# A change to a kernel

A Trainium2 kernel in raw Bass. Each change is traced through the code before it is run; then its result is given, and at the end why.

## The inputs

From the reference program:

~~~python
kernel_name = 'mk_adaln_d1_jaxref_r8_7fcaa9'
~~~

The reference program's inputs, by name, type and shape:

~~~text
L0_attn_x: float32 [8, 256, 256]
L0_attn_W_qkv: float32 [8192, 256]
L0_attn_W_z: float32 [4096, 256]
L0_attn_W_b: float32 [32, 256]
L0_attn_W_a: float32 [32, 256]
L0_attn_conv_w: float32 [8192, 4]
L0_attn_dt_bias: float32 [32]
L0_attn_A_log: float32 [32]
L0_attn_norm_w: float32 [128]
L0_attn_W_out: float32 [256, 4096]
L0_ffn_w_gate: float32 [256, 1024]
L0_ffn_w_up: float32 [256, 1024]
L0_ffn_w_down: float32 [1024, 256]
L0_c: float32 [8, 256]
L0_wmod: float32 [256, 1536]
~~~

## The kernel

This version passes the check below. Parts that the changes do not touch are left out, as marked.

~~~python
from contextlib import ExitStack
import concourse.bass as bass
from concourse import mybir
ALU = mybir.AluOpType
ACT = mybir.ActivationFunctionType
AXX = mybir.AxisListType.X
F32 = mybir.dt.float32
F16 = mybir.dt.float16
P = 128
B, T, C = 8, 256, 256
NK, PV = 16, 2
NV = NK * PV
# ... lines 13 to 15 left out
BG = 2
NB = B // BG
TL = BG * T // P
# ... lines 19 to 28 left out
def adaln_deltanet_ffn(nc, x, wqkv, wz, wout, nw, wba, dtb, alog, wgate, wup, wdown, cT, wmod, out):
    with ExitStack() as ctx:
# ... lines 31 to 117 left out
        osc = sb("osc", [P, 4, TL, PV])
# ... lines 119 to 133 left out
        f_c3 = sb("f_c3", [P, FF // 4], F16)
# ... lines 135 to 140 stand in the diff
            return S[name]
# ... lines 142 to 149 left out
        def _(sp):
            sp.dma_start(cT_sb[:], cT).then_inc(sig("setup_dma"), 16)
            sp.dma_start(wmod_sb[:], wmod).then_inc(sig("setup_dma"), 16)
            sp.dma_start(rows[0:1, 0:NV], dtb).then_inc(sig("setup_dma"), 16)
            sp.dma_start(rows[0:1, NV:2 * NV], alog).then_inc(sig("setup_dma"), 16)
# ... lines 155 to 171 stand in the diff
                with sp.Fori(0, NK - 1) as kh:
                    load_qkv(bp * NK + kh + 1, kh + 1)
                    load_zo(bp * NK + kh, kh)
                load_zo(bp * NK + (NK - 1), NK - 1)
# ... lines 176 to 181 stand in the diff
                n[0] += 1
# ... lines 183 to 229 left out
                gp.tensor_tensor(rstd[:], ve[:], mhalf[:, 0:TL], ALU.pow).then_inc(sig("ln_rstd"), 1)
# ... lines 231 to 267 stand in the diff
                decay_and_squares(bp * NK)
                with pool.Fori(bp * NK, bp * NK + NK - 1) as j:
                    head(j, j + 1)
                head(bp * NK + (NK - 1), None)
                layernorm_rstd(bp * 2 + 1)
        @block.tensor
        def _(pe):
# ... lines 275 to 299 left out
            def transpose_h(n):
                pe.wait_ge(sig("xn_ready"), n * TL + TL)
                for k in range(CK):
                    for t in range(TL):
# ... lines 304 to 310 stand in the diff
                                start=(k == 0), stop=(k == CK - 1))
# ... lines 312 to 318 left out
                    ins = m(bank_y[g][:], zero16[:, 0:P], zero16[:])
# ... lines 320 to 327 stand in the diff
                    m(grid(bank_p[g][:]), ident16[:], neg16[:].unsqueeze(1).broadcast_to([P, GU, P]),
                      start=False).then_inc(sig("decay_ps"), 1)
            def project(J, i):
                if i == 0:
                    pe.wait_ge(sig("wq_dma"), J * 16 + 16)
# ... lines 333 to 339 stand in the diff
                ins.then_inc(sig("proj_ps"), 1)
# ... lines 341 to 347 stand in the diff
                        ins = m(bank_p[i][:, c * 256:c * 256 + 256], hT[:, k, t * P:t * P + P], wz_sb[:, k, :],
# ... lines 349 to 362 stand in the diff
                ins.then_inc(sig("kt_ps"), 1)
                for p_, bk in enumerate((bank_a[1], bank_b[1])):
                    for t in range(TL):
                        ins = nc.tensor.transpose(bk[:, t * P:t * P + P], ccf[:, 2 + p_, t * P:t * P + P], ident[:])
                    ins.then_inc(sig("vt_ps"), 1)
# ... lines 368 to 372 left out
                for t in range(TL):
# ... lines 374 to 387 stand in the diff
                        ins = m(bank_a[g][:, i * P:i * P + P], units(f_hi, g)[:, i, :], ident16[:])
                    ins.then_inc(sig("f_ps"), 1)
                if J is not None:
                    decay(J, j)
                for l in range(6):
                    for g in range(BG):
                        c0 = j * 12 + 2 * l + g
                        if l == 0:
                            pe.wait_ge(sig("x1_ready"), j * 2 + g + 1)
                        else:
                            pe.wait_ge(sig("x_ready"), c0 - 1)
                        for i in range(GU):
                            ins = m(bank_a[g][:, i * P:i * P + P], units(f_hi, g)[:, i, :], units(inv, g)[:, i, :])
                        ins.then_inc(sig("y_ps"), 1)
                    if J is not None and l < 4:
# ... lines 403 to 407 left out
                    for g in range(BG):
                        c0 = j * 12 + 2 * l + g
# ... lines 410 to 416 stand in the diff
                        for i in range(GU):
                            ins = m(bank_b[g][:, i * P:i * P + P], units(ym, g)[:, i, :], units(invT, g)[:, i, :])
                        ins.then_inc(sig("xt_ps"), 1)
                        for i in range(GU):
                            ins = m(bank_a[g][:, i * P:i * P + P], units(invT, g)[:, i, :], units(ym, g)[:, i, :])
                        ins.then_inc(sig("x_ps"), 1)
                for g in range(BG):
                    pe.wait_ge(sig("x_ready"), j * 12 + 11 + g)
                    for i in range(GU):
                        o_ = bank_a[g][:, i * P:i * P + P]
                        xi = units(inv, g)[:, i, :]
                        m(o_, units(a_hi, g)[:, i, :], xi, stop=False)
                        m(o_, units(a_lo, g)[:, i, :], xi, start=False, stop=False)
                        ins = m(o_, ident16[:], xi, start=False)
                    ins.then_inc(sig("h_ps"), 1)
                for g in range(BG):
                    pe.wait_ge(sig("xt_ready"), j * 12 + 11 + g)
                    pe.wait_ge(sig("h_ready"), j * 2 + g + 1)
                    for i in range(GU):
                        ins = m(bank_b[g][:, i * P:i * P + P], units(ym, g)[:, i, :], units(invT, g)[:, i, :])
                    ins.then_inc(sig("t_ps"), 1)
                for g in range(BG):
                    pe.wait_ge(sig("t_ready"), j * 2 + g + 1)
                    for p_ in range(PV):
                        ins = m(bank_a[g][:, p_ * P:p_ * P + P], tt[:, GU * g + p_, :], v[:, CH * g, p_, :])
# ... lines 442 to 453 stand in the diff
                    pe.wait_ge(sig("s_ready"), j * 2 + g + 1)
                    t1 = (CH * g + 1) * P
# ... lines 456 to 462 stand in the diff
                for g in range(BG):
                    pe.wait_ge(sig("u1_ready"), j * 2 + g + 1)
                    for p_ in range(PV):
# ... lines 466 to 479 stand in the diff
                                start=False, stop=False)
                ins.then_inc(sig("y_sum"), 1)
            def ffn(bp):
# ... lines 483 to 491 stand in the diff
                                ins = m(bk[hf][:], hT[:, k, t * P:t * P + P], w_[:, k, hf * 512:hf * 512 + 512],
                                        start=(k == 0), stop=(k == CK - 1))
                    ins.then_inc(sig("gu_ps"), 1)
                    pe.wait_ge(sig("f_s_ready"), n_ * 4 + 4)
                    for hf in range(2):
                        for i in range(4):
                            c_ = (hf * 4 + i) * P
# ... lines 499 to 506 stand in the diff
            with pe.Fori(0, NB) as bp:
                pe.wait_ge(sig("gates_ready"), 2 * B)
                pe.wait_ge(sig("dtb_ready"), 1)
# ... lines 510 to 518 stand in the diff
                    project(bp * NK, i)
                with pe.Fori(bp * NK, bp * NK + NK - 1) as j:
                    head(j, j + 1)
                head(bp * NK + (NK - 1), None)
# ... lines 523 to 525 left out
        def _(act):
# ... lines 527 to 534 left out
            A(dtb_b[:], bank[2][:, 0:NV], ACT.Copy).then_inc(sig("dtb_ready"), 1)
# ... lines 536 to 542 stand in the diff
                          bias=modc[:, k * 6 + which, g:g + 1]).then_inc(sig("hT_ready"), 1)
            def beta_decay(bp):
                act.wait_ge(sig("ba_neg"), bp * 2 + 2)
                A(ba_t[:, 0], ba_t[:, 1], ACT.Exp).then_inc(sig("ba_exp"), 1)
                A(ba_t[:, 2], ba[:, :, 0:NV], ACT.Exp, scale=-1.0).then_inc(sig("ba_exp"), 1)
# ... lines 548 to 591 stand in the diff
                for l in range(6):
                    if J is not None and l < 4:
# ... lines 594 to 596 left out
                    for g in range(BG):
                        c0 = j * 12 + 2 * l + g
                        act.wait_ge(sig("x_ps"), c0 + 1)
# ... lines 600 to 635 stand in the diff
                    act.wait_ge(sig("goT_ps"), j * 2 + g + 1)
                    act.wait_ge(sig("oss_ready"), j * 2 + g + 1)
                    A(units(goT, g), grid(bank_a[g][:]), ACT.Copy).then_inc(sig("goT_ready"), 1)
            def ffn(bp):
# ... lines 640 to 654 stand in the diff
                h_rows(bp * 2, 0)
                beta_decay(bp)
                decay_exp(bp * NK)
                for i in range(4):
                    tap_last(bp * NK, i)
                with act.Fori(bp * NK, bp * NK + NK - 1) as j:
                    head(j, j + 1)
# ... lines 662 to 668 stand in the diff
            dve.wait_ge(sig("same_ps"), 1)
# ... lines 670 to 710 left out
            def layernorm(n, src, bp, x2_count):
# ... lines 712 to 728 stand in the diff
            def beta_decay(bp):
# ... lines 730 to 753 left out
                V.tensor_tensor(cols[:, BSUF], cols[:, BSUF], cols[:, BETA], ALU.mult).then_inc(sig("cols_ready"), 1)
# ... lines 755 to 766 stand in the diff
                                    gc[:, GU * g:GU * g + GU].unsqueeze(2).broadcast_to([P, GU, P]),
                                    ALU.mult).then_inc(sig("g_le_ready"), 1)
            def conv(J, i):
                src = bank_p[i % 2][:].rearrange("p (g t) -> p g t", g=BG)
# ... lines 771 to 777 stand in the diff
                dve.wait_ge(sig("z_tanh"), j * 2 + i + 1)
                V.scalar_tensor_tensor(zg[:, 2 * i:2 * i + 2].rearrange("p t v d -> p (t v d)"),
# ... lines 780 to 821 stand in the diff
                    V.tensor_tensor(units(inv, g), grid(bank_a[g][:]), mask[:, 0, :].unsqueeze(1).broadcast_to([P, GU, P]),
                                    ALU.mult).then_inc(sig("x1_ready"), 1)
# ... lines 824 to 830 stand in the diff
                        c0 = j * 12 + 2 * l + g
                        dve.wait_ge(sig("y_ps"), c0 + 1)
# ... lines 833 to 835 left out
                    if J is not None and l < 4:
                        conv(J, l)
# ... lines 838 to 847 stand in the diff
                    dve.wait_ge(sig("u0_ready"), j * 2 + g + 1)
                    V.tensor_tensor(us[:, g], u0[:, g],
# ... lines 850 to 874 stand in the diff
                                               ALU.mult, ALU.mult).then_inc(sig("go_ready"), 1)
            def residual(bp):
                for g in range(BG):
                    gx = gates[:, bass.ds(bp * BG + g, 1), 0].rearrange("p a c -> p (a c)")
# ... lines 879 to 886 stand in the diff
                    V.tensor_tensor(x2[:, t], x2[:, t], xs[:, t], ALU.add).then_inc(sig("x2_ready"), 1)
            def ffn(bp):
                for t in range(TL):
                    n_ = bp * TL + t
                    for hf in range(2):
                        dve.wait_ge(sig("f_tanh"), n_ * 2 + hf + 1)
                        fs = f_th[:, hf * 512:hf * 512 + 512]
# ... lines 894 to 903 stand in the diff
# ... lines 904 to 906 left out
                    dve.wait_ge(sig("f_cmp"), n_ * 3 + 3)
# ... lines 908 to 915 left out
                    dve.wait_ge(sig("f_part"), n_ * 4 + 4)
                    V.tensor_tensor(w[:, 1, 0], w[:, 0, 0], c03, ALU.add).then_inc(sig("f_wins"), 1)
                    V.tensor_tensor(w[:, 1, 1], w[:, 0, 1], c01, ALU.subtract).then_inc(sig("f_wins"), 1)
# ... lines 919 to 935 stand in the diff
                beta_decay(bp)
                decay_rhs(bp * NK, 0)
                for i in range(4):
                    conv(bp * NK, i)
                with dve.Fori(0, NK - 1) as kh:
                    head(bp * NK + kh, bp * NK + kh + 1, kh)
                head(bp * NK + (NK - 1), None, NK - 1)
# ... lines 943 to 946 left out
def kernel(**inputs):
# ... lines 948 to 951 left out
    qd = NK * P
# ... lines 953 to 956 left out
    for h in range(NK):
# ... lines 958 to 964 left out
    arrays = {
        "x": a["attn_x"].reshape(B * T, C),
        "wqkv": np.stack(heads),
        "wz": np.stack([rows128(a["attn_W_z"][h * PV * P:(h + 1) * PV * P].T) for h in range(NK)]),
        "wout": np.ascontiguousarray(a["attn_W_out"].T.reshape(NK, PV, P, C).transpose(0, 2, 1, 3)),
# ... lines 970 to 986 left out
~~~

## The check

Each version is built for the chip and then run in the instruction-level simulator with its race detector on. The run must end, and the outputs must be finite and agree with the reference within bounds. A version can fail by a data race, a semaphore race, a deadlock, NaN or inf, wrong values, a read of memory that it has not written, or a refusal by the build. The simulator fills memory that was never written with NaN and refuses most reads of bytes that still belong to an earlier tile.

## Change 1, to the kernel above

~~~diff
--- before.py
+++ after.py
@@ -135,6 +135,13 @@
         f_w = sb("f_w", [P, 2, 4, FF // 4], F16)
         yo = sb("yo", [P, C])
         S = {}
+        FREE = ("a_ready", "ahi_ready", "alo_ready", "ck_ready", "conv_step", "decay_beta", "decay_ps",
+            "down_ps", "f_h_ready", "f_ready", "f_sT_ps", "f_silu", "goT_ready", "go_ready",
+            "hT_ready", "h_ps", "kt_ps", "o0_ps", "o0_ready", "o1_ps", "o1_ready",
+            "osc_ready", "osq_ready", "out_dma", "pt_ready", "q_copied", "qs_ps", "qs_ready",
+            "r_ready", "rn_ready", "s_ps", "sq_ready", "ss_ps", "t_ps", "u0_ps",
+            "u1_ps", "us_ready", "vt_ps", "wo_ready", "x2_ready", "xnT_ps", "y_sum",
+            "yo_mul", "yo_ready", "z_gate", "z_ps")
         def sig(name):
             if name not in S:
                 S[name] = sem(name)
@@ -155,17 +162,17 @@
             sp.dma_start(nw_sb[:], nw).then_inc(sig("setup_dma"), 16)
             sp.dma_start(wba_sb[:], wba).then_inc(sig("setup_dma"), 16)
             with sp.Fori(0, NB) as bp:
-                sp.wait_ge(sig("x2_ready"), bp * TL)
+                sp.wait_ge(sig("x2_ready"), bp * TL + 1)
                 sp.dma_start(xs[:], x_t[bass.ds(bp, 1)].rearrange("a p t c -> p (a t) c")).then_inc(sig("x_dma"), 16)
                 def load_qkv(j, kh):
-                    sp.wait_ge(sig("conv_step"), j * 12)
+                    sp.wait_ge(sig("conv_step"), j * 12 + 1)
                     src = wqkv[kh] if isinstance(kh, int) else wqkv[bass.ds(kh, 1)].rearrange("a p n -> p (a n)")
                     sp.dma_start(wq_sb[:], src).then_inc(sig("wq_dma"), 16)
                 def load_zo(j, kh):
-                    sp.wait_ge(sig("z_ps"), j * 2)
+                    sp.wait_ge(sig("z_ps"), j * 2 + 1)
                     s1 = wz[kh] if isinstance(kh, int) else wz[bass.ds(kh, 1)].rearrange("a p k n -> p (a k) n")
                     sp.dma_start(wz_sb[:], s1).then_inc(sig("wz_dma"), 16)
-                    sp.wait_ge(sig("wo_ready"), j)
+                    sp.wait_ge(sig("wo_ready"), j + 1)
                     s2 = wout[kh] if isinstance(kh, int) else wout[bass.ds(kh, 1)].rearrange("a p k n -> p (a k) n")
                     sp.dma_start(wo_sb[:], s2).then_inc(sig("wo_dma"), 16)
                 load_qkv(bp * NK, 0)
@@ -176,6 +183,8 @@
         @block.gpsimd
         def _(pool):
             gp = nc.gpsimd
+            for name in FREE:
+                pool.sem_inc(sig(name), 1)
             cst = sig("pool_const")
             n = [0]
             def done(ins):
@@ -231,37 +240,37 @@
             def decay_and_squares(J):
                 for g in range(BG):
                     pool.wait_ge(sig("decay_exp"), J * 2 + g + 1)
-                    pool.wait_ge(sig("a_ready"), J * 2)
-                    pool.wait_ge(sig("pt_ready"), J * 2)
+                    pool.wait_ge(sig("a_ready"), J * 2 + 1)
+                    pool.wait_ge(sig("pt_ready"), J * 2 + 1)
                     gp.tensor_tensor(units(e_b, g)[:, :, 1:P + 1], units(e_raw, g),
                                      cg[:, 0].rearrange("p t v -> p (t v)")[:, GU * g:GU * g + GU].unsqueeze(2)
                                      .broadcast_to([P, GU, P]), ALU.mult).then_inc(sig("decay_beta"), 1)
-                pool.wait_ge(sig("conv_step"), J * 12 + 6)
-                pool.wait_ge(sig("ss_ps"), J)
+                pool.wait_ge(sig("conv_step"), J * 12 + 6 + 1)
+                pool.wait_ge(sig("ss_ps"), J + 1)
                 kq = cc[:, 0:2].rearrange("p b g t -> p b (g t)")
                 gp.tensor_tensor(sq[:], kq, kq, ALU.mult).then_inc(sig("sq_ready"), 1)
             def head(j, J):
                 pool.wait_ge(sig("ss_max"), j + 1)
-                pool.wait_ge(sig("osc_ready"), j * 5)
-                pool.wait_ge(sig("qs_ps"), j * 2)
-                pool.wait_ge(sig("conv_step"), j * 12 + 6)
+                pool.wait_ge(sig("osc_ready"), j * 5 + 1)
+                pool.wait_ge(sig("qs_ps"), j * 2 + 1)
+                pool.wait_ge(sig("conv_step"), j * 12 + 6 + 1)
                 gp.tensor_tensor(rn[:], n2[:], mhalf[:, 0:2 * TL], ALU.pow).then_inc(sig("rn_ready"), 1)
                 gp.tensor_copy(qT[:], cc[:, 1].rearrange("p g t -> p (g t)")).then_inc(sig("q_copied"), 1)
                 if J is not None:
                     decay_and_squares(J)
                 pool.wait_ge(sig("oss_ready"), j * 2 + 2)
-                pool.wait_ge(sig("go_ready"), j * 8)
+                pool.wait_ge(sig("go_ready"), j * 8 + 1)
                 qn = rn[:, TL:2 * TL].unsqueeze(2).broadcast_to([P, TL, PV])
                 cnt = sig("osc_ready")
                 gp.tensor_tensor(osc[:, 0], oss[:], qn, ALU.mult).then_inc(cnt, 1)
-                pool.wait_ge(cnt, j * 5 + 1)
+                pool.wait_ge(sig("osc_ready"), j * 5 + 1 + 1)
                 gp.tensor_tensor(osc[:, 1], osc[:, 0], qn, ALU.mult).then_inc(cnt, 1)
-                pool.wait_ge(cnt, j * 5 + 2)
+                pool.wait_ge(sig("osc_ready"), j * 5 + 2 + 1)
                 gp.tensor_tensor(osc[:, 2], osc[:, 1], eps[:, 1, 0:U].rearrange("p (t v) -> p t v", v=PV), ALU.add).then_inc(cnt, 1)
-                pool.wait_ge(cnt, j * 5 + 3)
+                pool.wait_ge(sig("osc_ready"), j * 5 + 3 + 1)
                 gp.tensor_tensor(osc[:, 0], osc[:, 2], mhalf[:, 0:U].rearrange("p (t v) -> p t v", v=PV),
                                  ALU.pow).then_inc(cnt, 1)
-                pool.wait_ge(cnt, j * 5 + 4)
+                pool.wait_ge(sig("osc_ready"), j * 5 + 4 + 1)
                 gp.tensor_tensor(osc[:, 3], osc[:, 0], qn, ALU.mult).then_inc(cnt, 1)
             with pool.Fori(0, NB) as bp:
                 layernorm_rstd(bp * 2)
@@ -304,7 +313,7 @@
                         ins = nc.tensor.transpose(bank_p[k][:, t * P:t * P + P], xn[:, t, k * P:k * P + P], ident[:])
                     ins.then_inc(sig("xnT_ps"), 1)
             def beta_decay(bp):
-                pe.wait_ge(sig("hT_ready"), bp * 8 + 4)
+                pe.wait_ge(sig("hT_ready"), bp * 8 + 4 + 1)
                 for t in range(TL):
                     for k in range(CK):
                         ins = m(bank[4][:, t * 2 * NV:(t + 1) * 2 * NV], hT[:, k, t * P:t * P + P], wba_sb[:, k, :],
@@ -320,8 +329,8 @@
             def decay(J, zprev):
                 for g in range(BG):
                     if zprev is not None:
-                        pe.wait_ge(sig("z_gate"), zprev * 2)
-                        pe.wait_ge(sig("o0_ready"), zprev * 2)
+                        pe.wait_ge(sig("z_gate"), zprev * 2 + 1)
+                        pe.wait_ge(sig("o0_ready"), zprev * 2 + 1)
                     pe.wait_ge(sig("g_le_ready"), J * 2 + g + 1)
                     rhs = units(g_le, g).rearrange("p u s -> p (u s)")
                     m(bank_p[g][:], gt[:], rhs, stop=False)
@@ -333,7 +342,7 @@
                 if i < 2:
                     pe.wait_ge(sig("decay_exp"), J * 2 + i + 1)
                 else:
-                    pe.wait_ge(sig("conv_step"), J * 12 + 3 * (i - 1))
+                    pe.wait_ge(sig("conv_step"), J * 12 + 3 * (i - 1) + 1)
                 for k in range(CK):
                     ins = m(bank_p[i % 2][:], wq_sb[:, k * NQ + i * P:k * NQ + i * P + P], hT[:, k, :],
                             start=(k == 0), stop=(k == CK - 1))
@@ -341,7 +350,7 @@
             def z_part(j, J, i):
                 if i == 0:
                     pe.wait_ge(sig("wz_dma"), j * 16 + 16)
-                pe.wait_ge(sig("conv_step"), (J if J is not None else j) * 12 + (9 if i == 0 else 12))
+                pe.wait_ge(sig("conv_step"), (J if J is not None else j) * 12 + (9 if i == 0 else 12) + 1)
                 for c in range(2):
                     t = 2 * i + c
                     for k in range(CK):
@@ -349,14 +358,14 @@
                                 start=(k == 0), stop=(k == CK - 1))
                 ins.then_inc(sig("z_ps"), 1)
             def head(j, J):
-                pe.wait_ge(sig("qs_ready"), j * 4)
-                pe.wait_ge(sig("sq_ready"), j + 1)
+                pe.wait_ge(sig("qs_ready"), j * 4 + 1)
+                pe.wait_ge(sig("sq_ready"), j + 1 + 1)
                 for b in range(2):
                     for t in range(TL):
                         ins = m(bank_b[0][:, b * TL + t:b * TL + t + 1], sq[:, b, t * P:t * P + P], ones[:, 0:1])
                 ins.then_inc(sig("ss_ps"), 1)
-                pe.wait_ge(sig("conv_step"), j * 12 + 12)
-                pe.wait_ge(sig("goT_ready"), j * 2)
+                pe.wait_ge(sig("conv_step"), j * 12 + 12 + 1)
+                pe.wait_ge(sig("goT_ready"), j * 2 + 1)
                 ccf = cc[:].rearrange("p b g t -> p b (g t)")
                 for t in range(TL):
                     ins = nc.tensor.transpose(bank_a[0][:, t * P:t * P + P], ccf[:, 0, t * P:t * P + P], ident[:])
@@ -374,14 +383,14 @@
                     ks_ = knT[:, t * P:t * P + P]
                     ins = m(bank_a[0][:, t * P:t * P + P], ks_, ks_)
                 ins.then_inc(sig("kk_ps"), 1)
-                pe.wait_ge(sig("q_copied"), j + 1)
+                pe.wait_ge(sig("q_copied"), j + 1 + 1)
                 for t in range(TL):
                     ins = m(bank_b[0][:, t * P:t * P + P], knT[:, t * P:t * P + P], qT[:, t * P:t * P + P])
                 ins.then_inc(sig("qk_ps"), 1)
                 for g in range(BG):
-                    pe.wait_ge(sig("f_ready"), j * 2 + g + 1)
+                    pe.wait_ge(sig("f_ready"), j * 2 + g + 1 + 1)
                     if g == 0:
-                        pe.wait_ge(sig("a_ready"), j * 2 + 2)
+                        pe.wait_ge(sig("a_ready"), j * 2 + 2 + 1)
                     else:
                         pe.wait_ge(sig("v_ready"), j * 2 + 2)
                     for i in range(GU):
@@ -410,7 +419,7 @@
                         if l == 0:
                             pe.wait_ge(sig("xt1_ready"), j * 2 + g + 1)
                             if g == 0:
-                                pe.wait_ge(sig("pt_ready"), j * 2 + 2)
+                                pe.wait_ge(sig("pt_ready"), j * 2 + 2 + 1)
                         else:
                             pe.wait_ge(sig("xt_ready"), c0 - 1)
                         pe.wait_ge(sig("ym_ready"), c0 + 1)
@@ -442,12 +451,12 @@
                     ins.then_inc(sig("u0_ps"), 1)
                 for g in range(BG):
                     pe.wait_ge(sig("u0_ready"), j * 2 + g + 1)
-                    pe.wait_ge(sig("z_gate"), j * 2 + 2)
+                    pe.wait_ge(sig("z_gate"), j * 2 + 2 + 1)
                     for p_ in range(PV):
                         ins = m(bank_p[g][:, p_ * P:p_ * P + P], pt[:, GU * g + p_, :], u0[:, g, p_, :])
                     ins.then_inc(sig("o0_ps"), 1)
                 for g in range(BG):
-                    pe.wait_ge(sig("us_ready"), j * 2 + g + 1)
+                    pe.wait_ge(sig("us_ready"), j * 2 + g + 1 + 1)
                     m(bank_a[g][:, 256:512], kn[:, CH * g, :],
                       us[:, g].rearrange("p v d -> p (v d)")).then_inc(sig("s_ps"), 1)
                 for g in range(BG):
@@ -456,7 +465,7 @@
                     m(bank_b[g][:, 0:256], knT[:, t1:t1 + P], st[:, g])
                     m(bank_b[g][:, 256:512], qT[:, t1:t1 + P], st[:, g]).then_inc(sig("qs_ps"), 1)
                 for g in range(BG):
-                    pe.wait_ge(sig("r_ready"), j * 4 + 2 * g + 2)
+                    pe.wait_ge(sig("r_ready"), j * 4 + 2 * g + 2 + 1)
                     for p_ in range(PV):
                         ins = m(bank_a[g][:, 256 + p_ * P:256 + p_ * P + P], tt[:, GU * g + PV + p_, :], rr[:, g, p_, :])
                     ins.then_inc(sig("u1_ps"), 1)
@@ -466,14 +475,14 @@
                         ins = m(bank_a[g][:, p_ * P:p_ * P + P], pt[:, GU * g + PV + p_, :], u1[:, g, p_, :])
                     ins.then_inc(sig("o1_ps"), 1)
                 for g in range(BG):
-                    pe.wait_ge(sig("go_ready"), j * 8 + 4 * g + 4)
+                    pe.wait_ge(sig("go_ready"), j * 8 + 4 * g + 4 + 1)
                     for i in range(GU):
                         ins = nc.tensor.transpose(bank_a[g][:, i * P:i * P + P], go[:, CH * g + i // PV, i % PV, :],
                                                   ident[:])
                     ins.then_inc(sig("goT_ps"), 1)
-                pe.wait_ge(sig("wo_ready"), j + 1)
-                for g in range(BG):
-                    pe.wait_ge(sig("goT_ready"), j * 2 + g + 1)
+                pe.wait_ge(sig("wo_ready"), j + 1 + 1)
+                for g in range(BG):
+                    pe.wait_ge(sig("goT_ready"), j * 2 + g + 1 + 1)
                     for i in range(GU):
                         c_ = i // PV
                         ins = m(bank_y[g][:, c_ * C:c_ * C + C], goT[:, GU * g + i, :], wo_n[:, i % PV, :],
@@ -483,9 +492,9 @@
                 for t in range(TL):
                     n_ = bp * TL + t
                     if t == 0:
-                        pe.wait_ge(sig("hT_ready"), bp * 8 + 8)
+                        pe.wait_ge(sig("hT_ready"), bp * 8 + 8 + 1)
                         pe.wait_ge(sig("ffn_w_dma"), 48)
-                    pe.wait_ge(sig("f_h_ready"), n_ * 2)
+                    pe.wait_ge(sig("f_h_ready"), n_ * 2 + 1)
                     for w_, bk in ((wg_sb, (bank[2], bank[3])), (wu_sb, (bank[4], bank[5]))):
                         for hf in range(2):
                             for k in range(CK):
@@ -499,8 +508,8 @@
                             ins = nc.tensor.transpose(bank[6 + hf][:, i * P:i * P + P], f_s[:, c_:c_ + P], ident[:])
                         ins.then_inc(sig("f_sT_ps"), 1)
                     pe.wait_ge(sig("f_sT_ready"), n_ * 2 + 2)
-                    pe.wait_ge(sig("x2_ready"), bp * TL + TL)
-                    pe.wait_ge(sig("yo_mul"), n_)
+                    pe.wait_ge(sig("x2_ready"), bp * TL + TL + 1)
+                    pe.wait_ge(sig("yo_mul"), n_ + 1)
                     for i in range(FF // P):
                         ins = m(bank[0][:, 0:C], f_sT[:, i, :], wd_sb[:, i, :], start=(i == 0), stop=(i == FF // P - 1))
                     ins.then_inc(sig("down_ps"), 1)
@@ -510,9 +519,9 @@
                 pe.wait_ge(sig("expA_ready"), 1)
                 pe.wait_ge(sig("modT_ready"), 1)
                 pe.wait_ge(sig("same_ready"), len(LEVELS))
-                pe.wait_ge(sig("f_h_ready"), bp * TL * 2)
+                pe.wait_ge(sig("f_h_ready"), bp * TL * 2 + 1)
                 transpose_h(bp * 2)
-                pe.wait_ge(sig("yo_mul"), bp * TL)
+                pe.wait_ge(sig("yo_mul"), bp * TL + 1)
                 beta_decay(bp)
                 decay(bp * NK, None)
                 for i in range(4):
@@ -536,7 +545,7 @@
             def h_rows(n, which):
                 act.wait_ge(sig("modc_ready"), n + 1)
                 for k in range(CK):
-                    act.wait_ge(sig("xnT_ps"), n * 2 + k + 1)
+                    act.wait_ge(sig("xnT_ps"), n * 2 + k + 1 + 1)
                     for g in range(BG):
                         A(hT[:, k, g * T:g * T + T], bank_p[k][:, g * T:g * T + T], ACT.Identity,
                           scale=modc[:, k * 6 + which + 1, g:g + 1],
@@ -548,44 +557,44 @@
                 act.wait_ge(sig("ba_exp"), bp * 2 + 1)
                 A(ba_t[:, 1], ba_t[:, 0], ACT.Ln, bias=1.0).then_inc(sig("ba_ln"), 1)
                 act.wait_ge(sig("cum_ps"), bp + 1)
-                act.wait_ge(sig("ck_ready"), bp * NK)
+                act.wait_ge(sig("ck_ready"), bp * NK + 1)
                 cum = bank[5][:, 0:3 * P].rearrange("p (k t h) -> p k t h", k=3, t=TL)
                 A(cols[:, EG:EG + 3], cum, ACT.Exp).then_inc(sig("cum_exp"), 1)
             def decay_exp(J):
                 for g in range(BG):
-                    act.wait_ge(sig("decay_ps"), J * 2 + g + 1)
-                    act.wait_ge(sig("decay_beta"), J * 2)
+                    act.wait_ge(sig("decay_ps"), J * 2 + g + 1 + 1)
+                    act.wait_ge(sig("decay_beta"), J * 2 + 1)
                     A(units(e_raw, g), grid(bank_p[g][:]), ACT.Exp).then_inc(sig("decay_exp"), 1)
             def tap_last(J, i):
                 act.wait_ge(sig("proj_ps"), J * 4 + i + 1)
                 if i == 0:
-                    act.wait_ge(sig("kt_ps"), J)
-                    act.wait_ge(sig("sq_ready"), J)
+                    act.wait_ge(sig("kt_ps"), J + 1)
+                    act.wait_ge(sig("sq_ready"), J + 1)
                 elif i == 1:
-                    act.wait_ge(sig("q_copied"), J)
+                    act.wait_ge(sig("q_copied"), J + 1)
                 else:
-                    act.wait_ge(sig("vt_ps"), J * 2)
+                    act.wait_ge(sig("vt_ps"), J * 2 + 1)
                 A(cc[:, i].rearrange("p g t -> p (g t)"), bank_p[i % 2][:], ACT.Copy,
                   scale=wconv[:, i, 3:4]).then_inc(sig("tap_last"), 1)
             def z_tanh(j, i):
-                act.wait_ge(sig("z_ps"), j * 2 + i + 1)
-                act.wait_ge(sig("z_gate"), j * 2)
+                act.wait_ge(sig("z_ps"), j * 2 + i + 1 + 1)
+                act.wait_ge(sig("z_gate"), j * 2 + 1)
                 A(zth[:, 2 * i:2 * i + 2].rearrange("p t d -> p (t d)"), bank_p[i][:], ACT.Tanh,
                   scale=0.5).then_inc(sig("z_tanh"), 1)
             def head(j, J):
-                act.wait_ge(sig("u0_ps"), j * 2)
-                act.wait_ge(sig("r_ready"), j * 4)
+                act.wait_ge(sig("u0_ps"), j * 2 + 1)
+                act.wait_ge(sig("r_ready"), j * 4 + 1)
                 for p_, bk in enumerate((bank_a[1], bank_b[1])):
-                    act.wait_ge(sig("vt_ps"), j * 2 + p_ + 1)
+                    act.wait_ge(sig("vt_ps"), j * 2 + p_ + 1 + 1)
                     A(v[:, :, p_, :], grid(bk[:]), ACT.Copy).then_inc(sig("v_ready"), 1)
                 act.wait_ge(sig("knT_ps"), j + 1)
-                act.wait_ge(sig("qs_ps"), j * 2)
+                act.wait_ge(sig("qs_ps"), j * 2 + 1)
                 A(knT[:], bank_b[0][:], ACT.Copy).then_inc(sig("knT_ready"), 1)
                 for g in range(BG):
-                    act.wait_ge(sig("a_ready"), j * 2 + g + 1)
-                    act.wait_ge(sig("h_ps"), j * 2)
-                    act.wait_ge(sig("f_ready"), j * 2)
-                    act.wait_ge(sig("alo_ready"), j * 2)
+                    act.wait_ge(sig("a_ready"), j * 2 + g + 1 + 1)
+                    act.wait_ge(sig("h_ps"), j * 2 + 1)
+                    act.wait_ge(sig("f_ready"), j * 2 + 1)
+                    act.wait_ge(sig("alo_ready"), j * 2 + 1)
                     A(units(a_hi, g), units(at, g), ACT.Copy).then_inc(sig("ahi_ready"), 1)
                 if J is not None:
                     decay_exp(J)
@@ -600,36 +609,36 @@
                         A(units(inv, g), grid(bank_a[g][:]), ACT.Copy).then_inc(sig("x_ready"), 1)
                         A(units(invT, g), grid(bank_b[g][:]), ACT.Copy).then_inc(sig("xt_ready"), 1)
                 for g in range(BG):
-                    act.wait_ge(sig("t_ps"), j * 2 + g + 1)
-                    act.wait_ge(sig("u1_ps"), j * 2)
+                    act.wait_ge(sig("t_ps"), j * 2 + g + 1 + 1)
+                    act.wait_ge(sig("u1_ps"), j * 2 + 1)
                     A(units(tt, g), grid(bank_b[g][:]), ACT.Copy).then_inc(sig("t_ready"), 1)
                 for g in range(BG):
-                    act.wait_ge(sig("u0_ps"), j * 2 + g + 1)
-                    act.wait_ge(sig("o0_ps"), j * 2)
+                    act.wait_ge(sig("u0_ps"), j * 2 + g + 1 + 1)
+                    act.wait_ge(sig("o0_ps"), j * 2 + 1)
                     A(u0[:, g].rearrange("p v d -> p (v d)"), bank_a[g][:, 0:256], ACT.Copy).then_inc(sig("u0_ready"), 1)
                 for g in range(BG):
-                    act.wait_ge(sig("s_ps"), j * 2 + g + 1)
-                    act.wait_ge(sig("qs_ps"), j * 2)
+                    act.wait_ge(sig("s_ps"), j * 2 + g + 1 + 1)
+                    act.wait_ge(sig("qs_ps"), j * 2 + 1)
                     A(st[:, g], bank_a[g][:, 256:512], ACT.Copy).then_inc(sig("s_ready"), 1)
                 for g in range(BG):
-                    act.wait_ge(sig("o0_ps"), j * 2 + g + 1)
-                    act.wait_ge(sig("go_ready"), j * 8)
+                    act.wait_ge(sig("o0_ps"), j * 2 + g + 1 + 1)
+                    act.wait_ge(sig("go_ready"), j * 8 + 1)
                     A(o[:, CH * g].rearrange("p v d -> p (v d)"), bank_p[g][:, 0:256], ACT.Copy).then_inc(sig("o0_ready"), 1)
                 for g in range(BG):
-                    act.wait_ge(sig("qs_ps"), j * 2 + g + 1)
-                    act.wait_ge(sig("r_ready"), j * 4 + 2 * g + 2)
-                    act.wait_ge(sig("o1_ready"), j * 2)
+                    act.wait_ge(sig("qs_ps"), j * 2 + g + 1 + 1)
+                    act.wait_ge(sig("r_ready"), j * 4 + 2 * g + 2 + 1)
+                    act.wait_ge(sig("o1_ready"), j * 2 + 1)
                     for p_ in range(PV):
                         A(qs[:, g, p_], bank_b[g][:, 256 + p_ * P:256 + p_ * P + P], ACT.Copy,
                           scale=ck[:, EG, CH * g + 1, p_:p_ + 1]).then_inc(sig("qs_ready"), 1)
                 for g in range(BG):
-                    act.wait_ge(sig("u1_ps"), j * 2 + g + 1)
-                    act.wait_ge(sig("o1_ps"), j * 2)
+                    act.wait_ge(sig("u1_ps"), j * 2 + g + 1 + 1)
+                    act.wait_ge(sig("o1_ps"), j * 2 + 1)
                     A(u1[:, g].rearrange("p v d -> p (v d)"), bank_a[g][:, 256:512], ACT.Copy).then_inc(sig("u1_ready"), 1)
                 for g in range(BG):
-                    act.wait_ge(sig("o1_ready"), j * 2 + g + 1)
-                    act.wait_ge(sig("o0_ready"), j * 2 + g + 1)
-                    act.wait_ge(sig("y_sum"), j)
+                    act.wait_ge(sig("o1_ready"), j * 2 + g + 1 + 1)
+                    act.wait_ge(sig("o0_ready"), j * 2 + g + 1 + 1)
+                    act.wait_ge(sig("y_sum"), j + 1)
                     A(units(osq, g), o[:, CH * g:CH * g + CH].rearrange("p t v d -> p (t v) d"),
                       ACT.Square).then_inc(sig("osq_ready"), 1)
                 for g in range(BG):
@@ -640,15 +649,15 @@
                 for t in range(TL):
                     n_ = bp * TL + t
                     act.wait_ge(sig("gu_ps"), n_ + 1)
-                    act.wait_ge(sig("f_silu"), n_ * 2)
+                    act.wait_ge(sig("f_silu"), n_ * 2 + 1)
                     for hf in range(2):
                         A(f_th[:, hf * 512:hf * 512 + 512], bank[2 + hf][:], ACT.Tanh,
                           scale=0.5).then_inc(sig("f_tanh"), 1)
-                    act.wait_ge(sig("down_ps"), n_)
+                    act.wait_ge(sig("down_ps"), n_ + 1)
                     for hf in range(2):
-                        act.wait_ge(sig("f_sT_ps"), n_ * 2 + hf + 1)
+                        act.wait_ge(sig("f_sT_ps"), n_ * 2 + hf + 1 + 1)
                         A(f_sT[:, 4 * hf:4 * hf + 4], grid(bank[6 + hf][:]), ACT.Copy).then_inc(sig("f_sT_ready"), 1)
-                    act.wait_ge(sig("yo_ready"), n_ + 1)
+                    act.wait_ge(sig("yo_ready"), n_ + 1 + 1)
                     act.dma_start(out_t[bass.ds(bp, 1)].rearrange("a t p c -> p (a t) c")[:, t, :],
                                   yo[:]).then_inc(sig("out_dma"), 16)
             with act.Fori(0, NB) as bp:
@@ -662,7 +671,7 @@
                 head(bp * NK + (NK - 1), None)
                 h_rows(bp * 2 + 1, 3)
                 ffn(bp)
-            act.wait_ge(sig("out_dma"), NB * TL * 16)
+            act.wait_ge(sig("out_dma"), NB * TL * 16 + 1)
         @block.vector
         def _(dve):
             V = nc.vector
@@ -712,17 +721,17 @@
                 if x2_count is None:
                     dve.wait_ge(sig("x_dma"), bp * 16 + 16)
                 else:
-                    dve.wait_ge(sig("x2_ready"), x2_count)
+                    dve.wait_ge(sig("x2_ready"), x2_count + 1)
                 for t in range(TL):
                     V.bn_stats(stats[:, t, :], src[:, t, :]).then_inc(sig("ln_stats"), 1)
                 dve.wait_ge(sig("ln_stats"), n * TL + TL)
-                dve.wait_ge(sig("hT_ready"), n * 4)
+                dve.wait_ge(sig("hT_ready"), n * 4 + 1)
                 V.tensor_scalar(modc[:], modT[:, :, bass.ds(bp * BG, BG)], 1.0, None,
                                 ALU.mult).then_inc(sig("modc_ready"), 1)
                 for t in range(TL):
                     V.bn_aggr(mv[:, t, :], stats[:, t, :]).then_inc(sig("ln_aggr"), 1)
                 dve.wait_ge(sig("ln_rstd"), n + 1)
-                dve.wait_ge(sig("xnT_ps"), n * 2)
+                dve.wait_ge(sig("xnT_ps"), n * 2 + 1)
                 for t in range(TL):
                     V.tensor_scalar(xn[:, t, :], src[:, t, :], mv[:, t, 0:1], rstd[:, t:t + 1], ALU.subtract,
                                     ALU.mult).then_inc(sig("xn_ready"), 1)
@@ -755,12 +764,12 @@
                 dve.wait_ge(sig("cols_ready"), bp * 2 + 2)
                 dve.wait_ge(sig("g_ready"), bp + 1)
             def decay_rhs(J, kh):
-                dve.wait_ge(sig("decay_beta"), J * 2)
+                dve.wait_ge(sig("decay_beta"), J * 2 + 1)
                 V.tensor_scalar(cg[:], cols[:, 0:2, :, bass.ds(kh * PV, PV)]
                                 if not isinstance(kh, int) else cols[:, 0:2, :, kh * PV:kh * PV + PV], 1.0, None,
                                 ALU.mult).then_inc(sig("cg_ready"), 1)
                 dve.wait_ge(sig("cg_ready"), J + 1)
-                dve.wait_ge(sig("decay_ps"), J * 2)
+                dve.wait_ge(sig("decay_ps"), J * 2 + 1)
                 gc = cg[:, 1].rearrange("p t v -> p (t v)")
                 for g in range(BG):
                     V.tensor_tensor(units(g_le, g), le[:].unsqueeze(1).broadcast_to([P, GU, P]),
@@ -771,7 +780,7 @@
                 dve.wait_ge(sig("tap_last"), J * 4 + i + 1)
                 for s in range(1, TAPS):
                     if s > 1:
-                        dve.wait_ge(sig("conv_step"), J * 12 + 3 * i + s - 1)
+                        dve.wait_ge(sig("conv_step"), J * 12 + 3 * i + s - 1 + 1)
                     V.scalar_tensor_tensor(cc[:, i, :, s:T], src[:, :, 0:T - s], wconv[:, i, 3 - s:4 - s],
                                            cc[:, i, :, s:T], ALU.mult, ALU.add).then_inc(sig("conv_step"), 1)
             def z_gate(j, i):
@@ -780,42 +789,42 @@
                                        zth[:, 2 * i:2 * i + 2].rearrange("p t d -> p (t d)"), 1.0, bank_p[i][:],
                                        ALU.add, ALU.mult).then_inc(sig("z_gate"), 1)
             def head(j, J, kh):
-                dve.wait_ge(sig("qs_ready"), j * 4)
-                dve.wait_ge(sig("us_ready"), j * 2)
+                dve.wait_ge(sig("qs_ready"), j * 4 + 1)
+                dve.wait_ge(sig("us_ready"), j * 2 + 1)
                 V.tensor_scalar(ck[:].rearrange("p k t v -> p (k t) v"),
                               (cols[:, :, :, bass.ds(kh * PV, PV)] if not isinstance(kh, int)
                                else cols[:, :, :, kh * PV:kh * PV + PV]).rearrange("p k t v -> p (k t) v"),
                               1.0, None, ALU.mult).then_inc(sig("ck_ready"), 1)
-                dve.wait_ge(sig("ss_ps"), j + 1)
-                dve.wait_ge(sig("rn_ready"), j)
+                dve.wait_ge(sig("ss_ps"), j + 1 + 1)
+                dve.wait_ge(sig("rn_ready"), j + 1)
                 V.tensor_scalar(n2[:], bank_b[0][:, 0:2 * TL], EPS_K2, None, ALU.max).then_inc(sig("ss_max"), 1)
-                dve.wait_ge(sig("kt_ps"), j + 1)
-                dve.wait_ge(sig("rn_ready"), j + 1)
-                dve.wait_ge(sig("s_ps"), j * 2)
+                dve.wait_ge(sig("kt_ps"), j + 1 + 1)
+                dve.wait_ge(sig("rn_ready"), j + 1 + 1)
+                dve.wait_ge(sig("s_ps"), j * 2 + 1)
                 V.tensor_tensor(kn[:], grid(bank_a[0][:]), rn[:, 0:TL].unsqueeze(2).broadcast_to([P, TL, P]),
                                 ALU.mult).then_inc(sig("kn_ready"), 1)
-                dve.wait_ge(sig("decay_beta"), j * 2 + 2)
+                dve.wait_ge(sig("decay_beta"), j * 2 + 2 + 1)
                 for g in range(BG):
                     dve.wait_ge(sig("kk_ps"), j + 1)
-                    dve.wait_ge(sig("ahi_ready"), j * 2)
+                    dve.wait_ge(sig("ahi_ready"), j * 2 + 1)
                     V.tensor_tensor(at[:, GU * g:GU * g + GU].rearrange("p (t v) s -> p t v s", v=PV),
                                     units(e_b, g)[:, :, 0:P].rearrange("p (t v) s -> p t v s", v=PV),
                                     grid(bank_a[0][:])[:, CH * g:CH * g + CH].unsqueeze(2).broadcast_to([P, CH, PV, P]),
                                     ALU.mult).then_inc(sig("a_ready"), 1)
                 for g in range(BG):
-                    dve.wait_ge(sig("ahi_ready"), j * 2 + g + 1)
+                    dve.wait_ge(sig("ahi_ready"), j * 2 + g + 1 + 1)
                     V.tensor_tensor(units(f_hi, g), ident16[:].unsqueeze(1).broadcast_to([P, GU, P]), units(a_hi, g),
                                     ALU.subtract).then_inc(sig("f_ready"), 1)
                 for g in range(BG):
                     dve.wait_ge(sig("qk_ps"), j + 1)
-                    dve.wait_ge(sig("o1_ps"), j * 2)
+                    dve.wait_ge(sig("o1_ps"), j * 2 + 1)
                     V.tensor_tensor(pt[:, GU * g:GU * g + GU].rearrange("p (t v) s -> p t v s", v=PV),
                                     units(e_b, g)[:, :, 1:P + 1].rearrange("p (t v) s -> p t v s", v=PV),
                                     grid(bank_b[0][:])[:, CH * g:CH * g + CH].unsqueeze(2).broadcast_to([P, CH, PV, P]),
                                     ALU.mult).then_inc(sig("pt_ready"), 1)
                 for g in range(BG):
-                    dve.wait_ge(sig("f_ready"), j * 2 + g + 1)
-                    dve.wait_ge(sig("t_ps"), j * 2)
+                    dve.wait_ge(sig("f_ready"), j * 2 + g + 1 + 1)
+                    dve.wait_ge(sig("t_ps"), j * 2 + 1)
                     V.tensor_tensor(units(invT, g), maskT1[:].unsqueeze(1).broadcast_to([P, GU, P]), units(f_hi, g),
                                     ALU.mult).then_inc(sig("xt1_ready"), 1)
                     dve.wait_ge(sig("f_ps"), j * 2 + g + 1)
@@ -824,7 +833,7 @@
                 if J is not None:
                     decay_rhs(J, kh + 1)
                 for g in range(BG):
-                    dve.wait_ge(sig("a_ready"), j * 2 + g + 1)
+                    dve.wait_ge(sig("a_ready"), j * 2 + g + 1 + 1)
                     V.tensor_tensor(units(a_lo, g), units(at, g), units(a_hi, g), ALU.subtract).then_inc(sig("alo_ready"), 1)
                 for l in range(6):
                     for g in range(BG):
@@ -838,10 +847,10 @@
                     if l >= 4:
                         z_gate(j, l - 4)
                 dve.wait_ge(sig("wo_dma"), j * 16 + 16)
-                dve.wait_ge(sig("y_sum"), j)
+                dve.wait_ge(sig("y_sum"), j + 1)
                 V.tensor_scalar(wo_n[:], wo_sb[:], nw_sb[:, 0:1], 0.5 * P ** 0.5, ALU.mult, ALU.mult).then_inc(sig("wo_ready"), 1)
                 for g in range(BG):
-                    dve.wait_ge(sig("h_ps"), j * 2 + g + 1)
+                    dve.wait_ge(sig("h_ps"), j * 2 + g + 1 + 1)
                     V.tensor_tensor(units(ym, g), twoI[:].unsqueeze(1).broadcast_to([P, GU, P]), grid(bank_a[g][:]),
                                     ALU.subtract).then_inc(sig("h_ready"), 1)
                 for g in range(BG):
@@ -850,25 +859,25 @@
                                     ck[:, BSUF, CH * g].unsqueeze(2).broadcast_to([P, PV, P]),
                                     ALU.mult).then_inc(sig("us_ready"), 1)
                 for g in range(BG):
-                    dve.wait_ge(sig("qs_ps"), j * 2 + g + 1)
+                    dve.wait_ge(sig("qs_ps"), j * 2 + g + 1 + 1)
                     for p_ in range(PV):
                         V.scalar_tensor_tensor(rr[:, g, p_], bank_b[g][:, p_ * P:p_ * P + P],
                                                ck[:, NEGP, CH * g + 1, p_:p_ + 1], v[:, CH * g + 1, p_],
                                                ALU.mult, ALU.add).then_inc(sig("r_ready"), 1)
                 for g in range(BG):
-                    dve.wait_ge(sig("o1_ps"), j * 2 + g + 1)
-                    dve.wait_ge(sig("qs_ready"), j * 4 + 2 * g + 2)
-                    dve.wait_ge(sig("osq_ready"), j * 2)
+                    dve.wait_ge(sig("o1_ps"), j * 2 + g + 1 + 1)
+                    dve.wait_ge(sig("qs_ready"), j * 4 + 2 * g + 2 + 1)
+                    dve.wait_ge(sig("osq_ready"), j * 2 + 1)
                     V.tensor_tensor(o[:, CH * g + 1].rearrange("p v d -> p (v d)"), bank_a[g][:, 0:256],
                                     qs[:, g].rearrange("p v d -> p (v d)"), ALU.add).then_inc(sig("o1_ready"), 1)
                 for g in range(BG):
-                    dve.wait_ge(sig("osq_ready"), j * 2 + g + 1)
-                    dve.wait_ge(sig("osc_ready"), j * 5)
+                    dve.wait_ge(sig("osq_ready"), j * 2 + g + 1 + 1)
+                    dve.wait_ge(sig("osc_ready"), j * 5 + 1)
                     V.tensor_reduce(oss[:, CH * g:CH * g + CH].rearrange("p t v -> p (t v)"), units(osq, g), AXX,
                                     ALU.add).then_inc(sig("oss_ready"), 1)
-                dve.wait_ge(sig("osc_ready"), j * 5 + 5)
-                dve.wait_ge(sig("z_gate"), j * 2 + 2)
-                dve.wait_ge(sig("o1_ready"), j * 2 + 2)
+                dve.wait_ge(sig("osc_ready"), j * 5 + 5 + 1)
+                dve.wait_ge(sig("z_gate"), j * 2 + 2 + 1)
+                dve.wait_ge(sig("o1_ready"), j * 2 + 2 + 1)
                 for t in range(TL):
                     for p_ in range(PV):
                         V.scalar_tensor_tensor(go[:, t, p_], o[:, t, p_], osc[:, 3, t, p_:p_ + 1], zg[:, t, p_],
@@ -879,8 +888,8 @@
                     for c_ in range(CH):
                         t = CH * g + c_
                         if t == 0:
-                            dve.wait_ge(sig("y_sum"), bp * NK + NK)
-                            dve.wait_ge(sig("yo_ready"), bp * TL)
+                            dve.wait_ge(sig("y_sum"), bp * NK + NK + 1)
+                            dve.wait_ge(sig("yo_ready"), bp * TL + 1)
                         V.tensor_tensor(x2[:, t], bank_y[g][:, c_ * C:c_ * C + C], gx, ALU.mult).then_inc(sig("x2_mul"), 1)
                 for t in range(TL):
                     dve.wait_ge(sig("x2_mul"), bp * TL + t + 1)
@@ -894,10 +903,10 @@
                         V.scalar_tensor_tensor(f_a[:, hf * 512:hf * 512 + 512], fs, 1.0, bank[2 + hf][:], ALU.add,
                                                ALU.mult).then_inc(sig("f_silu"), 1)
                     for hf in range(2):
-                        dve.wait_ge(sig("f_silu"), n_ * 2 + hf + 1)
+                        dve.wait_ge(sig("f_silu"), n_ * 2 + hf + 1 + 1)
                         V.tensor_tensor(f_h[:, hf * 512:hf * 512 + 512], f_a[:, hf * 512:hf * 512 + 512],
                                         bank[4 + hf][:], ALU.mult).then_inc(sig("f_h_ready"), 1)
-                    dve.wait_ge(sig("f_h_ready"), n_ * 2 + 2)
+                    dve.wait_ge(sig("f_h_ready"), n_ * 2 + 2 + 1)
                     V.scalar_tensor_tensor(f_a, f_h, -1.0, f_h, ALU.mult, ALU.max).then_inc(sig("f_abs"), 1)
                     dve.wait_ge(sig("f_abs"), n_ + 1)
                     a4 = f_a.rearrange("p (n f) -> p n f", f=4)
@@ -919,17 +928,17 @@
                     V.tensor_tensor(w[:, 1, 2], w[:, 0, 2], c12, ALU.subtract).then_inc(sig("f_wins"), 1)
                     V.tensor_tensor(w[:, 1, 3], w[:, 0, 3], c23, ALU.add).then_inc(sig("f_wins"), 1)
                     dve.wait_ge(sig("f_wins"), n_ * 4 + 4)
-                    dve.wait_ge(sig("f_sT_ps"), n_ * 2)
+                    dve.wait_ge(sig("f_sT_ps"), n_ * 2 + 1)
                     h4 = f_h.rearrange("p (n f) -> p n f", f=4)
                     s4 = f_s.rearrange("p (n f) -> p n f", f=4)
                     for i, (op, thr) in enumerate(((ALU.is_ge, 2.0), (ALU.is_ge, 1.0), (ALU.is_ge, 0.0), (ALU.is_le, 1.0))):
                         V.scalar_tensor_tensor(s4[:, :, i], w[:, 1, i], thr, h4[:, :, i], op,
                                                ALU.mult).then_inc(sig("f_s_ready"), 1)
-                    dve.wait_ge(sig("down_ps"), n_ + 1)
-                    dve.wait_ge(sig("out_dma"), n_ * 16)
+                    dve.wait_ge(sig("down_ps"), n_ + 1 + 1)
+                    dve.wait_ge(sig("out_dma"), n_ * 16 + 1)
                     gx = gates[:, bass.ds(bp * BG + t // CH, 1), 1].rearrange("p a c -> p (a c)")
                     V.tensor_tensor(yo[:], bank[0][:, 0:C], gx, ALU.mult).then_inc(sig("yo_mul"), 1)
-                    dve.wait_ge(sig("yo_mul"), n_ + 1)
+                    dve.wait_ge(sig("yo_mul"), n_ + 1 + 1)
                     V.tensor_tensor(yo[:], yo[:], x2[:, t], ALU.add).then_inc(sig("yo_ready"), 1)
             with dve.Fori(0, NB) as bp:
                 layernorm(bp * 2, xs, bp, None)
~~~

### Trace

1. Hunks in the diff's order.
- Line 135: adds the tuple `FREE`, 46 semaphore names, and no buffer.
- SP (155): the waits on `x2_ready`, `conv_step`, `z_ps` and `wo_ready` go up by one.
- Pool (176): `pool.sem_inc(sig(name), 1)` for each name of `FREE`, ahead of the Pool work.
- Pool (231): +1 on `a_ready`, `pt_ready`, `conv_step`, `ss_ps`, `osc_ready`, `qs_ps`, `go_ready`. The alias `cnt` is replaced in waits by the name.
- PE (304 to 518): +1 on waits of `hT_ready`, `z_gate`, `o0_ready`, `conv_step`, `qs_ready`, `sq_ready`, `goT_ready`, `q_copied`, `f_ready`, `a_ready`, `pt_ready`, `us_ready`, `r_ready`, `go_ready`, `wo_ready`, `f_h_ready`, `x2_ready`, `yo_mul`.
- ACT (536 to 668): +1 on waits of `xnT_ps`, `ck_ready`, `decay_ps`, `vt_ps`, `a_ready`, `t_ps`, `u0_ps`, `s_ps`, `o0_ps`, `qs_ps`, `u1_ps`, `osq` inputs and others, and the FFN waits on names of `FREE` and the `out_dma` wait.
- DVE (712 to 935): +1 on the matching waits.
No shape, bank or index changes.

2. Sizes: `TL = 2 * 256 // 128` = 4, `NB` = 4, and j runs 0 to 63 in all. The intended rule is that each name in `FREE` starts at 1, so every wait on it must be one higher.

3. Can a producer's increment reach a `FREE` semaphore before the Pool credit, so that a shifted wait is met by the wrong increment? The earliest producers hang on `xn_ready`, and DVE reaches that only after `dve.wait_ge(sig("ln_rstd"), n + 1)`. Pool issues the `ln_rstd` operation after its loop of `sem_inc`. PE's `xnT_ps` waits on `xn_ready`, ACT's `hT_ready` waits on `xnT_ps`, and the projections, convolutions and heads follow those. First increments by PE, ACT and DVE therefore come after the credits. That closes the question for the printed lines.

4. Does a first wait still pass? SP at bp=0 waits `x2_ready >= 1`; the credit supplies it. `load_qkv(0, 0)` waits `conv_step >= 1`, likewise. `load_zo(0, 0)` needs `z_ps >= 1` and `wo_ready >= 1`, both in `FREE`. Pool itself never waits on a credited name before its increments. No deadlock arises here.

5. Middle trip j=5: `pe.wait_ge(sig("sq_ready"), j + 1 + 1)` asks 7. Pool has produced 6 square operations by then, plus the credit, so 7. Last trip j=63: `dve.wait_ge(sig("osc_ready"), j * 5 + 5 + 1)` asks 321, and 64*5 + 1 = 321. These agree. The Pool chain also agrees: at j=0 its waits ask 2, 3, 4, 5 after 1, 2, 3, 4 own increments plus the credit.

6. `out_dma` mixes an increment of 1 with increments of 16. The final wait asks NB*TL*16 + 1 = 257, and 16 stores give 256 + 1. DVE asks n_*16 + 1 before rewriting `yo`, and the store of n_ waits for that write, so only one store is in flight and no partial count can stand in for a full one. The Trainium skill (DMA: Bandwidth & Descriptors) asks that a DMA semaphore be 0 at first DMA use and be waited on at multiples of 16. This use departs from that advice, but the arithmetic holds, and whether a builder check objects is not shown.

7. Is every printed wait on a `FREE` name raised? The names go against the unchanged lines. `x1_ready`, `x_ready`, `xt_ready`, `v_ready`, `t_ready`, `s_ready`, `u1_ready`, `h_ready`, `y_ps`, `f_tanh`, `gu_ps` and `f_sT_ready` are not in `FREE`, so their unraised waits are right.

8. `goT_ps` is in `FREE`. Its producer is PE: `ins.then_inc(sig("goT_ps"), 1)` after the four transposes of group g into `bank_a[g]`. Its consumer is in ACT's head, just after line 635, outside every hunk: `act.wait_ge(sig("goT_ps"), j * 2 + g + 1)`. That wait is not raised. Every other printed wait on a credited name is.

9. Numbers for it. At j=0, g=0 ACT asks `goT_ps >= 1`, and the Pool credit alone gives 1. At g=1 it asks 2, which is the credit plus group 0's transposes. At j=5, g=0 it asks 11, which is the credit plus the 10 increments of heads 0 to 4. At j=63, g=1 it asks 128, again one group short. So ACT is always released one group early.

10. Does the other wait supply the order? `act.wait_ge(sig("oss_ready"), j * 2 + g + 1)` is met by DVE's `tensor_reduce`. The transposes come later: PE waits `go_ready`, which DVE increments after `osc_ready >= j*5 + 6`, and Pool starts that chain only after `oss_ready >= j*2 + 2`. `oss_ready` thus precedes the transposes and proves nothing about them.

11. Does ACT's own queue supply it? The previous ACT operations are the `osq` squares, which need `o1_ready` and `o0_ready`, again upstream of `go`. Nothing orders PE's transpose before ACT's `A(units(goT, g), grid(bank_a[g][:]), ACT.Copy)`.

12. Does anything order that copy before the transpose, so that it would be only a stale read? PE waits on `go_ready` before the transposes and on `goT_ready` for head j's own copies only after both groups. The copy's increment is `goT_ready`, and its wait for head j follows those transposes. The copy reads all of `bank_a[0]` while PE may write the same bank and partitions, with no edge either way. The Trainium skill (PSUM) says two engines on one bank and quadrant at once are a collision that the hardware does not arbitrate.

13. Is it an unwritten read instead? `bank_a[g]` columns 0:256 hold the o1 product and 256:512 the u1 product at that time, so its bytes are written. Is it a semaphore race? Credit and transposes are ordered (step 3), so the wait has a definite meeting increment; it simply is the wrong one.

14. Remaining places: the FFN waits `f_silu`, `f_h_ready`, `down_ps`, `yo_mul` and `yo_ready` are all raised. Left-out lines could hold further waits, on which nothing is claimed.

15. Weighing: the unraised `goT_ps` wait is certain on every schedule, from head 0, and leaves ACT's PSUM read unordered with PE's write of `bank_a[g]`. Stale transposes would also give wrong values, but only at the end of the run, after the detector meets the pair. The `out_dma` credit is a lesser doubt. The forecast is a data race on `bank_a`.

Verdict before the run: it fails with a data race (chance of passing: 3 in 100).

### Result

The version passed the check.

## Why change 1 passed

A near version failed with a data race:

~~~text
RaceCondition: Single-core race (core 0)
READ(osc) without proper synchronization with prior op WRITE(osc) which is Pool instruction #54, but this READ is only synchronized with Pool instructions through #50.
Prior Instruction I-328 :  PL TensorTensor wait:S[go_ready]>=R[Pool_tmp_325] out=[dt.float32@osc_set:[[32, 128], [1, 8]]] in=[dt.float32@oss_set:[[8, 128], [1, 8]], dt.float32@rn_set+4:[[8, 128], [1, 4], [0, 2]]] op=AluOpType.mult  update:S[osc_ready]++1
[cut]
~~~

From that version to this one (the hunks that bear on the fault; 5 others are left out):

~~~diff
--- before.py
+++ after.py
@@ -264,12 +264,12 @@
                 cnt = sig("osc_ready")
                 gp.tensor_tensor(osc[:, 0], oss[:], qn, ALU.mult).then_inc(cnt, 1)
-                pool.wait_ge(cnt, j * 5 + 1)
+                pool.wait_ge(sig("osc_ready"), j * 5 + 1 + 1)
                 gp.tensor_tensor(osc[:, 1], osc[:, 0], qn, ALU.mult).then_inc(cnt, 1)
-                pool.wait_ge(cnt, j * 5 + 2)
+                pool.wait_ge(sig("osc_ready"), j * 5 + 2 + 1)
                 gp.tensor_tensor(osc[:, 2], osc[:, 1], eps[:, 1, 0:U].rearrange("p (t v) -> p t v", v=PV), ALU.add).then_inc(cnt, 1)
-                pool.wait_ge(cnt, j * 5 + 3)
+                pool.wait_ge(sig("osc_ready"), j * 5 + 3 + 1)
                 gp.tensor_tensor(osc[:, 0], osc[:, 2], mhalf[:, 0:U].rearrange("p (t v) -> p t v", v=PV),
                                  ALU.pow).then_inc(cnt, 1)
-                pool.wait_ge(cnt, j * 5 + 4)
+                pool.wait_ge(sig("osc_ready"), j * 5 + 4 + 1)
                 gp.tensor_tensor(osc[:, 3], osc[:, 0], qn, ALU.mult).then_inc(cnt, 1)
             with pool.Fori(0, NB) as bp:
~~~

The rule comes from the code: a semaphore that starts at 1 needs each of its waits one higher. `FREE` holds 46 names, and every printed wait on one of them is raised. The wait `act.wait_ge(sig("goT_ps"), j * 2 + g + 1)` stays unraised rightly: `FREE` lists `"goT_ready"`, not `goT_ps`, so it counts PE's transposes from 0.

The easiest break is in Pool's `head`, where four waits went through the alias `cnt = sig("osc_ready")`. The passing version writes `pool.wait_ge(sig("osc_ready"), j * 5 + 1 + 1)` and likewise for +2, +3 and +4. At j=0 the first asks 2: the credit plus the first multiply.

The near version kept `pool.wait_ge(cnt, j * 5 + 1)`, which at j=0 the credit alone meets. Its message names the prior WRITE(osc) as I-328, Pool #54, the multiply of `oss` after `go_ready`, while the READ is synchronized only through #50. The reader is not printed; likely it is the next multiply, reading `osc[:, 0]`.

The start is ordered too: DVE reaches `xn_ready` only after `ln_rstd`, which Pool issues after the credits. The simulator's pass does not settle `out_dma`, credited before its DMAs: the DMA skill page says a DMA semaphore must be 0 at first DMA use. A chip run was not run.

The trace in hindsight. The forecast was wrong. Step 8 states "`goT_ps` is in `FREE`". The printed tuple reads `"f_silu", "goT_ready", "go_ready"`; the consumer's name was taken for the producer's. Looking the name up in `FREE` once more, as step 7 did for its unraised waits, would have shown that `goT_ps` gets no credit.

Step 9, step 11's claim that nothing orders the transposes before the copy, and step 12's "with no edge either way" fall with it; step 10 holds, since `oss_ready` does come before the transposes. At j=0, g=0 the wait for 1 needs group 0's transposes. At j=63, g=1 the wait for 128 needs all 128 increments. That wait is the edge from PE's transposes to ACT's copy out of `bank_a[g]`. Step 15's certain race therefore does not exist, and step 13's claim that the increment is the wrong one is false.

Steps 3 to 7 hold on recount, and step 8's remark that every other printed credited wait is raised is true. Step 6's doubt, the `out_dma` credit, is in the passing version, with 257 as its final count; the check accepted it, and the chip was not run.

To carry over. When a change gives some semaphores a starting credit, match each name letter by letter between the credit list and every wait, keeping pairs such as `goT_ps` and `goT_ready` apart. Include waits that reach a credited semaphore through an alias such as `cnt`.
